# A change to a kernel

A Trainium2 kernel in Tile for eight cores. Each change is traced through the code before it is run; then its result is given, and at the end why.

## The inputs

From the reference program:

~~~python
kernel_name = 'mk_flamingo_gated_d1_seqx_r4_c33102'
~~~

The reference program's inputs, by name, type and shape, before any split over the cores:

~~~text
x: bfloat16 [4, 1024, 256]
ctx_1024: bfloat16 [4, 154, 256]
g_xattn: bfloat16 [1]
g_ffn: bfloat16 [1]
L0_xattn_w_sim: bfloat16 [768]
L0_xattn_b_sim: bfloat16 [1]
L0_xattn_W_qv: bfloat16 [1024, 256]
L0_xattn_b_qv: bfloat16 [256]
L0_ffn_w_gate: bfloat16 [768, 256]
L0_ffn_w_up: bfloat16 [768, 256]
L0_ffn_w_down: bfloat16 [256, 768]
~~~

## The kernel

This version passes the check below. Lines that stand in the diff are not repeated here, as marked.

~~~python
from concourse import bass, mybir
from concourse.masks import make_identity
F32 = mybir.dt.float32
BF = mybir.dt.bfloat16
FP16 = mybir.dt.float16
I16 = mybir.dt.int16
U16 = mybir.dt.uint16
# ... lines 8 to 14 stand in the diff
    return {
        "x": (("core_a", "core_b"), "hbm", None),
        "ctx_1024": (("core_a", "core_b"), None, None),
        "L0_ffn_w_gate": (ALL, None),
        "L0_ffn_w_up": (ALL, None),
        "L0_ffn_w_down": (ALL, None),
# ... lines 21 to 343 stand in the diff
~~~

## The check

Each version is built for the chip and then run in the instruction-level simulator with its race detector on. The run must end, and the outputs must be finite and agree with the reference within bounds. A version can fail by a data race, a semaphore race, a deadlock, NaN or inf, wrong values, a read of memory that it has not written, or a refusal by the build. The simulator fills memory that was never written with NaN and refuses most reads of bytes that still belong to an earlier tile. Tile gives a tile its slot at its first write; tiles of one tag take their slots in the order in which the code first writes them, while other ready work may be reordered; a deadlock over slots is found when the kernel is built.

## Change 1, to the kernel above

~~~diff
--- before.py
+++ after.py
@@ -8,7 +8,9 @@
 ALU = mybir.AluOpType
 AX = mybir.AxisListType
 ACTF = mybir.ActivationFunctionType
+ET = mybir.EngineType
 QMAX = 32767.0
+RND = 12582912.0
 GROUP = [list(range(8))]
 ALL = ("core_a", "core_b", "hbm")
 def input_shard_spec():
@@ -21,323 +23,419 @@
     }
 def kernel(tc, ins, outs):
     nc = tc.nc
-    out = outs[0]
-    V, S, G, PE = nc.vector, nc.scalar, nc.gpsimd, nc.tensor
     with (
         tc.sbuf_pool(name="const", bufs=1) as cp,
         tc.sbuf_pool(name="work", bufs=1) as wp,
         tc.psum_pool(name="ps", bufs=1) as pp,
+        tc.manual_schedule(engines={ET.PE, ET.Activation, ET.DVE, ET.Pool, ET.SP}),
     ):
-        x = wp.tile([128, 4, 256], BF, name="x")
-        nc.sync.dma_start(out=x[:], in_=ins["x"][0].rearrange("(p t) d -> p t d", t=4))
-        dec = cp.tile([77, 2, 256], BF, name="dec")
-        nc.scalar.dma_start(out=dec[:], in_=ins["ctx_1024"][0].rearrange("(p a) d -> p a d", a=2))
-        wsim = cp.tile([6, 128], BF, name="wsim")
-        nc.sync.dma_start(out=wsim[:], in_=ins["L0_xattn_w_sim"].rearrange("(k p) -> k p", p=128))
-        wgu = cp.tile([96, 2, 256], BF, name="wgu")
-        nc.scalar.dma_start(out=wgu[:, 0, :], in_=ins["L0_ffn_w_up"][:, :])
-        nc.sync.dma_start(out=wgu[:, 1, :], in_=ins["L0_ffn_w_gate"][:, :])
-        wdn = cp.tile([64, 384], BF, name="wdn")
-        for g2 in range(2):
-            nc.scalar.dma_start(out=wdn[g2 * 32:(g2 + 1) * 32, :], in_=ins["L0_ffn_w_down"][:, g2 * 384:(g2 + 1) * 384])
-        W = cp.tile([128, 8, 256], BF, name="W")
-        nc.sync.dma_start(out=W[:], in_=ins["L0_xattn_W_qv"].rearrange("(k p) n -> p k n", p=128))
-        gsc = cp.tile([128, 2], BF, name="gsc")
-        G.dma_start(out=gsc[:, 0:1], in_=ins["g_xattn"].rearrange("(o f) -> o f", o=1).broadcast_to([128, 1]))
-        G.dma_start(out=gsc[:, 1:2], in_=ins["g_ffn"].rearrange("(o f) -> o f", o=1).broadcast_to([128, 1]))
-        bsim = cp.tile([1, 1], BF, name="bsim")
-        G.dma_start(out=bsim[:], in_=ins["L0_xattn_b_sim"].rearrange("(o f) -> o f", o=1))
-        bqv = cp.tile([1, 256], BF, name="bqv")
-        G.dma_start(out=bqv[:], in_=ins["L0_xattn_b_qv"].rearrange("(o f) -> o f", o=1))
-        ident = cp.tile([128, 128], BF, name="ident")
-        make_identity(nc, ident[:])
-        identh = cp.tile([128, 128], FP16, name="identh")
-        make_identity(nc, identh[:])
-        identf = cp.tile([128, 128], F32, name="identf")
-        make_identity(nc, identf[:])
-        ones = cp.tile([128, 128], BF, name="ones")
-        V.memset(ones[:], 1.0)
-        onesf = cp.tile([128, 128], F32, name="onesf")
-        V.memset(onesf[:], 1.0)
-        eps = cp.tile([128, 1], F32, name="eps")
-        V.memset(eps[:], 1e-5)
-        def ps(shape, dt, tag, name, bufs=1):
-            return pp.tile(shape, dt, tag=tag, name=name, bufs=bufs)
-        def bcast(src, F, name, dt=F32):
-            ev = wp.tile([128, 8, F], dt, name=f"ev_{name}")
-            with tc.collective(replica_groups=GROUP, shared_outs=[ev[:]], sems=1) as cc:
-                inc = cc.remote_dma_broadcast_einops(ev[:], src, remote_sem=cc.sems[0], repeat="R p f -> S p R f")
-                cc.wait_inc(cc.sems[0], inc, acquire=[ev[:]])
-            return ev
-        def allpart_max(ml, k, name):
-            bp = ps([128, k, 128], F32, "small", f"bp_{name}")
-            for i in range(k):
-                PE.matmul(bp[:, i, :], ml[:, i:i + 1].broadcast_to([128, 128]), identf[:], start=True, stop=True)
-            r = wp.tile([128, k], F32, name=f"apm_{name}")
-            V.tensor_reduce(out=r[:], in_=bp[:], op=ALU.max, axis=AX.X)
-            return r
-        def gmax(ml, k, name):
-            r = allpart_max(ml, k, name)
-            ev = bcast(r[:], k, name)
-            g = wp.tile([128, k], F32, name=f"gm_{name}")
-            V.tensor_reduce(out=g[:], in_=ev[:].rearrange("p r k -> p k r"), op=ALU.max, axis=AX.X)
-            return g
-        def scales(g, k, name):
-            s = wp.tile([128, k], F32, name=f"s_{name}")
-            V.tensor_scalar(out=s[:], in0=g[:], scalar1=1.0 / QMAX, scalar2=1e-12, op0=ALU.mult, op1=ALU.max)
-            rs = wp.tile([128, k], F32, name=f"rs_{name}")
-            V.reciprocal(out=rs[:], in_=s[:])
-            return s, rs
-        def absmax_tree(src, n, name):
-            r = wp.tile([128, 1], F32, name=f"trm_{name}")
-            V.tensor_reduce(out=r[:], in_=src, op=ALU.max, axis=AX.X, apply_absolute_value=True)
-            return r
-        th = cp.tile([128, 2], F32, name="th")
-        S.activation(out=th[:], in_=gsc[:], func=ACTF.Exp, scale=2.0)
-        V.tensor_scalar(out=th[:], in0=th[:], scalar1=1.0, scalar2=None, op0=ALU.add)
-        V.reciprocal(out=th[:], in_=th[:])
-        V.tensor_scalar(out=th[:], in0=th[:], scalar1=-2.0, scalar2=1.0, op0=ALU.mult, op1=ALU.add)
-        def layernorm(src, dst, name):
-            st = wp.tile([128, 4, 6], F32, name=f"st_{name}")
-            mv = wp.tile([128, 4, 2], F32, name=f"mv_{name}")
-            for t in range(4):
-                V.bn_stats(out=st[:, t, :], in_=src[:, t, :])
-                V.bn_aggr(out=mv[:, t, :], in_=st[:, t, :])
-            rstd = wp.tile([128, 4], F32, name=f"rstd_{name}")
-            S.activation(out=rstd[:], in_=mv[:, :, 1], func=ACTF.Ln, bias=eps[:, 0:1])
-            S.activation(out=rstd[:], in_=rstd[:], func=ACTF.Exp, scale=-0.5)
-            for t in range(4):
-                V.tensor_scalar(out=dst[:, t, :], in0=src[:, t, :], scalar1=mv[:, t, 0:1], scalar2=rstd[:, t:t + 1],
-                                op0=ALU.subtract, op1=ALU.mult)
+        ev = {}
+        for n in ("x", "g", "u", "g2", "o"):
+            ev[n] = wp.tile([128, 9, 1], F32, name=f"ev_{n}")
+        evp = wp.tile([128, 8, 4], F32, name="evp")
+        wall = wp.tile([128, 8, 576], BF, name="wall")
+        every = wp.tile([128, 8, 4, 256], BF, name="every")
+        body(tc, nc, ins, outs[0], cp, wp, pp, ev, evp, wall, every)
+def body(tc, nc, ins, out, cp, wp, pp, ev, evp, wall, every):
+    V, S, G, PE = nc.vector, nc.scalar, nc.gpsimd, nc.tensor
+    shared = [e[:, 0:8, :] for e in ev.values()] + [evp[:], wall[:], every[:]]
+    def ps(shape, dt, tag, name):
+        return pp.tile(shape, dt, tag=tag, name=name, bufs={"b": 3, "t": 2}[tag])
+    x = wp.tile([128, 4, 256], BF, name="x")
+    xin = ins["x"][0].rearrange("(p t) d -> p t d", t=4)
+    dec = cp.tile([77, 2, 256], BF, name="dec")
+    wsim = cp.tile([6, 128], BF, name="wsim")
+    wgu = cp.tile([96, 2, 256], BF, name="wgu")
+    wdn = cp.tile([64, 384], BF, name="wdn")
+    W = cp.tile([128, 8, 256], BF, name="W")
+    gsc = cp.tile([128, 2], BF, name="gsc")
+    bsim = cp.tile([1, 1], BF, name="bsim")
+    bqv = cp.tile([1, 256], BF, name="bqv")
+    nc.sync.dma_start(out=x[:, 0:2, :], in_=xin[:, 0:2, :])
+    S.dma_start(out=dec[:], in_=ins["ctx_1024"][0].rearrange("(p a) d -> p a d", a=2))
+    nc.sync.dma_start(out=x[:, 2:4, :], in_=xin[:, 2:4, :])
+    S.dma_start(out=wsim[:], in_=ins["L0_xattn_w_sim"].rearrange("(k p) -> k p", p=128))
+    S.preload_act_table_set("natural_log_exp_and_others")
+    nc.sync.dma_start(out=bsim[:], in_=ins["L0_xattn_b_sim"].rearrange("(o f) -> o f", o=1))
+    nc.sync.dma_start(out=wgu[:, 0, :], in_=ins["L0_ffn_w_up"][:, :])
+    nc.sync.dma_start(out=wgu[:, 1, :], in_=ins["L0_ffn_w_gate"][:, :])
+    nc.sync.dma_start(out=W[:], in_=ins["L0_xattn_W_qv"].rearrange("(k p) n -> p k n", p=128))
+    for a in range(2):
+        nc.sync.dma_start(out=wdn[a * 32:(a + 1) * 32, :], in_=ins["L0_ffn_w_down"][:, a * 384:(a + 1) * 384])
+    nc.sync.dma_start(out=bqv[:], in_=ins["L0_xattn_b_qv"].rearrange("(o f) -> o f", o=1))
+    nc.sync.dma_start(out=gsc[:, 0:1], in_=ins["g_xattn"].rearrange("(o f) -> o f", o=1).broadcast_to([128, 1]))
+    nc.sync.dma_start(out=gsc[:, 1:2], in_=ins["g_ffn"].rearrange("(o f) -> o f", o=1).broadcast_to([128, 1]))
+    identf = cp.tile([128, 128], F32, name="identf")
+    make_identity(nc, identf[:])
+    ident = cp.tile([128, 128], BF, name="ident")
+    identh = cp.tile([128, 128], FP16, name="identh")
+    ones = cp.tile([128, 256], BF, name="ones")
+    V.memset(ones[:], 1.0)
+    eps = cp.tile([128, 1], F32, name="eps")
+    V.memset(eps[:], 1e-5)
+    V.tensor_copy(out=ident[:], in_=identf[:])
+    V.memset(ev["x"][:, 8, :], QMAX * 1e-12)
+    pid = V.partition_id()
+    fill = ps([128, 512], F32, "b", "fill0")
+    def warm(n, w=256):
+        for _ in range(n):
+            PE.matmul(fill[:, 0:w], ones[:, 0:128], ones[:, 0:w], start=True, stop=True)
+    with tc.collective(replica_groups=GROUP, shared_outs=shared, sems=11) as cc:
+        semi = {n: cc.sems[k] for k, n in enumerate(("pair", "w", "x", "g", "u", "g2", "o", "y0", "y1", "y2", "y3"))}
+        def send(dst, src, n):
+            return cc.remote_dma_broadcast_einops(dst, src, remote_sem=semi[n], repeat="R p f -> S p R f")
+        def arrive(n, inc, dst):
+            cc.wait_inc(semi[n], inc, acquire=[dst])
+        st = wp.tile([128, 4, 6], F32, name="st")
+        mv = wp.tile([128, 4, 2], F32, name="mv")
+        rstd = wp.tile([128, 4], F32, name="rstd")
         enc = wp.tile([128, 4, 256], BF, name="enc")
-        layernorm(x, enc, "a")
-        encT = wp.tile([128, 2, 4, 128], BF, name="encT")
-        for h in range(2):
-            tp = ps([128, 2, 2, 128], BF, "tp", f"tpe{h}", bufs=2)
-            for t2 in range(2):
-                for dt in range(2):
-                    PE.transpose(tp[:, dt, t2, :], enc[:, 2 * h + t2, dt * 128:(dt + 1) * 128], ident[:])
-            (V.tensor_copy if h == 0 else S.copy)(out=encT[:, :, 2 * h:2 * h + 2, :], in_=tp[:])
+        encT = wp.tile([128, 2, 2, 2, 128], BF, name="encT")
+        decT = cp.tile([128, 2, 2, 77], BF, name="decT")
         wsT = cp.tile([128, 6], F32, name="wsT")
         w2T = cp.tile([128, 2], BF, name="w2T")
-        tpw = ps([128, 6], BF, "small", "tpw")
+        GT = cp.tile([128, 2, 154], BF, name="GT")
+        crow = cp.tile([1, 154], FP16, name="crow")
+        warm(10)
+        tpw = ps([128, 6], BF, "t", "tpw")
+        tpc = ps([128, 2, 2, 78], BF, "t", "tpc")
         PE.transpose(tpw[:], wsim[:], ident[0:6, 0:6])
-        V.tensor_copy(out=wsT[:], in_=tpw[:])
-        V.tensor_copy(out=w2T[:], in_=tpw[:, 2:4])
-        tpc = ps([128, 2, 2, 78], BF, "tp", "tpc", bufs=2)
         for dt in range(2):
             for a in range(2):
                 PE.transpose(tpc[:, dt, a, 0:77], dec[:, a, dt * 128:(dt + 1) * 128], ident[0:77, 0:77])
-        decT = cp.tile([128, 2, 2, 77], BF, name="decT")
-        V.tensor_copy(out=decT[:], in_=tpc[:, :, :, 0:77])
-        GT = cp.tile([128, 2, 154], BF, name="GT")
-        for dt in range(2):
-            V.tensor_scalar(out=GT[:, dt, :], in0=decT[:, dt].rearrange("p a j -> p (a j)"),
+        for h in range(2):
+            for t in (2 * h, 2 * h + 1):
+                V.bn_stats(out=st[:, t, :], in_=x[:, t, :])
+                V.bn_aggr(out=mv[:, t, :], in_=st[:, t, :])
+            if h == 0:
+                V.tensor_copy(out=wsT[:], in_=tpw[:])
+                S.copy(out=decT[:], in_=tpc[:, :, :, 0:77])
+                S.copy(out=w2T[:], in_=tpw[:, 2:4])
+            r = rstd[:, 2 * h:2 * h + 2]
+            S.activation(out=r, in_=mv[:, 2 * h:2 * h + 2, 1], func=ACTF.Ln, bias=eps[:, 0:1])
+            S.activation(out=r, in_=r, func=ACTF.Exp, scale=-0.5)
+        for dt in range(2):
+            G.tensor_scalar(out=GT[:, dt, :], in0=decT[:, dt].rearrange("p a j -> p (a j)"),
                             scalar1=wsT[:, 4 + dt:5 + dt], scalar2=wsT[:, dt:dt + 1], op0=ALU.mult, op1=ALU.add)
-        crow_ps = ps([1, 154], F32, "small", "crow_ps")
-        for dt in range(2):
-            PE.matmul(crow_ps[:], w2T[:, dt:dt + 1], decT[:, dt].rearrange("p a j -> p (a j)"), start=dt == 0, stop=dt == 1)
-        crow = cp.tile([1, 154], FP16, name="crow")
-        V.tensor_scalar(out=crow[:], in0=crow_ps[:], scalar1=bsim[:, 0:1], scalar2=None, op0=ALU.add)
+        crow_ps = ps([1, 154], F32, "t", "crow_ps")
+        PE.matmul(crow_ps[:], bsim[:], ones[0:1, 0:154], start=True, stop=False)
+        for dt in range(2):
+            PE.matmul(crow_ps[:], w2T[:, dt:dt + 1], decT[:, dt].rearrange("p a j -> p (a j)"), start=False, stop=dt == 1)
+        S.copy(out=crow[:], in_=crow_ps[:])
+        warm(4)
+        sp = ps([128, 2, 512], F32, "b", "sim")
         nmx = wp.tile([128, 4], F32, name="nmx")
         ssum = wp.tile([128, 4], F32, name="ssum")
         rsum = wp.tile([128, 4], F32, name="rsum")
         A = wp.tile([128, 4, 2, 77], BF, name="A")
-        ATall = wp.tile([77, 2, 4, 128], BF, name="ATall")
-        for h in range(2):
-            sp = ps([128, 2, 154], F32, "sim", f"sim{h}", bufs=2)
+        AT = wp.tile([77, 2, 2, 2, 128], BF, name="AT")
+        def norm(h):
+            for t in (2 * h, 2 * h + 1):
+                V.tensor_scalar(out=enc[:, t, :], in0=x[:, t, :], scalar1=mv[:, t, 0:1], scalar2=rstd[:, t:t + 1],
+                                op0=ALU.subtract, op1=ALU.mult)
+        def encode(h):
+            tp = ps([128, 2, 2, 128], BF, "t", f"tpe{h}")
+            for t2 in range(2):
+                for dt in range(2):
+                    PE.transpose(tp[:, dt, t2, :], enc[:, 2 * h + t2, dt * 128:(dt + 1) * 128], ident[:])
+            S.copy(out=encT[:, h], in_=tp[:])
+        def simil(h):
+            for t2 in range(2):
+                o = sp[:, h, t2 * 154:(t2 + 1) * 154]
+                PE.matmul(o, ones[0:1, 0:128], crow[:], start=True, stop=False)
+                for dt in range(2):
+                    PE.matmul(o, encT[:, h, dt, t2, :], GT[:, dt, :], start=False, stop=dt == 1)
+        norm(0)
+        norm(1)
+        V.tensor_copy(out=identh[:], in_=identf[:])
+        encode(0)
+        encode(1)
+        simil(0)
+        simil(1)
+        def absmax_blocks(src, np_, nb, name):
+            am = cp.tile([np_, nb], F32, name=f"am_{name}")
+            V.tensor_reduce(out=am[:], in_=src.rearrange("p (b k) -> p b k", k=32), op=ALU.max, axis=AX.X,
+                            apply_absolute_value=True)
+            sc = cp.tile([np_, nb], F32, name=f"sc_{name}")
+            V.tensor_scalar(out=sc[:], in0=am[:], scalar1=1.0 / 7.0, scalar2=1e-12, op0=ALU.mult, op1=ALU.max)
+            V.tensor_scalar(out=am[:], in0=am[:], scalar1=7e-12, scalar2=None, op0=ALU.max)
+            V.reciprocal(out=am[:], in_=am[:])
+            V.tensor_scalar(out=am[:], in0=am[:], scalar1=7.0, scalar2=None, op0=ALU.mult)
+            return am, sc
+        def dequant(src, am, sc, np_, nb, dst, name):
+            q = cp.tile([np_, nb, 32], F32, name=f"q_{name}")
+            G.tensor_tensor(out=q[:], in0=src.rearrange("p (b k) -> p b k", k=32),
+                            in1=am[:].unsqueeze(2).broadcast_to([np_, nb, 32]), op=ALU.mult)
+            G.tensor_scalar(out=q[:], in0=q[:], scalar1=RND, scalar2=RND, op0=ALU.add, op1=ALU.subtract)
+            G.tensor_tensor(out=dst.rearrange("p (b k) -> p b k", k=32), in0=q[:],
+                            in1=sc[:].unsqueeze(2).broadcast_to([np_, nb, 32]), op=ALU.mult)
+        wguq = cp.tile([96, 512], BF, name="wguq")
+        wdnq = cp.tile([64, 384], BF, name="wdnq")
+        amg, scg = absmax_blocks(wgu[:].rearrange("p a k -> p (a k)"), 96, 16, "gu")
+        dequant(wgu[:].rearrange("p a k -> p (a k)"), amg, scg, 96, 16, wguq[:], "gu")
+        nmn = wp.tile([128, 1], F32, name="nmn")
+        pay = wp.tile([128, 4], F32, name="pay")
+        be = wp.tile([128, 4], BF, name="be")
+        for h in range(2):
+            V.tensor_reduce(out=nmx[:, 2 * h:2 * h + 2], in_=sp[:, h, 0:308].rearrange("p (t j) -> p t j", t=2),
+                            op=ALU.max, axis=AX.X, negate=True)
             for t2 in range(2):
                 t = 2 * h + t2
-                PE.matmul(sp[:, t2, :], ones[0:1, :], crow[:], start=True, stop=False)
-                for dt in range(2):
-                    PE.matmul(sp[:, t2, :], encT[:, dt, t, :], GT[:, dt, :], start=False, stop=dt == 1)
-            V.tensor_reduce(out=nmx[:, 2 * h:2 * h + 2], in_=sp[:], op=ALU.max, axis=AX.X, negate=True)
-            for t2 in range(2):
-                t = 2 * h + t2
-                S.activation(out=A[:, t].rearrange("p a j -> p (a j)"), in_=sp[:, t2, :], func=ACTF.Exp,
-                             bias=nmx[:, t:t + 1], accum_out=ssum[:, t:t + 1])
-            V.reciprocal(out=rsum[:, 2 * h:2 * h + 2], in_=ssum[:, 2 * h:2 * h + 2])
-            tpa = ps([77, 2, 2, 128], BF, "tp", f"tpa{h}", bufs=2)
-            for t2 in range(2):
-                t = 2 * h + t2
-                V.tensor_scalar(out=A[:, t], in0=A[:, t], scalar1=rsum[:, t:t + 1], scalar2=None, op0=ALU.mult)
-                for a in range(2):
-                    PE.transpose(tpa[:, a, t2, :], A[:, t, a, :], ident[:])
-            S.copy(out=ATall[:, :, 2 * h:2 * h + 2, :], in_=tpa[:])
-        nmn = wp.tile([128, 1], F32, name="nmn")
+                S.activation(out=A[:, t].rearrange("p a j -> p (a j)"), in_=sp[:, h, t2 * 154:(t2 + 1) * 154],
+                             func=ACTF.Exp, bias=nmx[:, t:t + 1], accum_out=ssum[:, t:t + 1])
         V.tensor_reduce(out=nmn[:], in_=nmx[:], op=ALU.min, axis=AX.X)
-        mx1 = wp.tile([128, 1], F32, name="mx1")
-        V.tensor_scalar(out=mx1[:], in0=nmn[:], scalar1=-1.0, scalar2=None, op0=ALU.mult)
-        pay = wp.tile([128, 4], F32, name="pay")
-        lm = allpart_max(mx1, 1, "lm")
-        V.tensor_copy(out=pay[:, 0:1], in_=lm[:])
-        be = wp.tile([128, 4], BF, name="be")
-        nlm = wp.tile([128, 1], F32, name="nlm")
-        V.tensor_scalar(out=nlm[:], in0=lm[:], scalar1=-1.0, scalar2=None, op0=ALU.mult)
-        S.activation(out=be[:], in_=nmx[:], func=ACTF.Exp, scale=-1.0, bias=nlm[:, 0:1])
-        vz = ps([128, 4], F32, "small", "vz")
+        D1 = wp.tile([77, 2, 256], BF, name="D1")
+        d1p = ps([77, 2, 256], F32, "t", "d1p")
+        for a in range(2):
+            PE.matmul(d1p[:, a, :], ones[0:1, 0:77], bqv[:], start=True, stop=False)
+            for dt in range(2):
+                PE.matmul(d1p[:, a, :], decT[:, dt, a, :], W[:, 2 + dt, :], start=False, stop=dt == 1)
+        yp = ps([128, 4, 256], F32, "b", "yp")
+        lmp = ps([128, 128], F32, "t", "lmp")
+        PE.transpose(lmp[:], nmn[:, 0:1].broadcast_to([128, 128]), identf[:])
+        V.tensor_reduce(out=pay[:, 0:1], in_=lmp[:], op=ALU.min, axis=AX.X)
+        S.activation(out=be[:], in_=nmx[:], func=ACTF.Exp, scale=-1.0, bias=pay[:, 0:1])
+        S.copy(out=D1[:], in_=d1p[:])
+        for t in range(4):
+            for dt in range(2):
+                PE.matmul(yp[:, t, :], encT[:, t // 2, dt, t % 2, :], W[:, dt, :], start=dt == 0, stop=False)
+        vz = ps([128, 4], F32, "t", "vz")
         for dt in range(2):
             for t in range(4):
                 PE.matmul(vz[:, dt:dt + 1], enc[:, t, dt * 128:(dt + 1) * 128], be[:, t:t + 1], start=t == 0, stop=t == 3)
         for t in range(4):
-            PE.matmul(vz[:, 2:3], ones[:], be[:, t:t + 1], start=t == 0, stop=t == 3)
+            PE.matmul(vz[:, 2:3], ones[:, 0:128], be[:, t:t + 1], start=t == 0, stop=t == 3)
+        def normA(h):
+            V.reciprocal(out=rsum[:, 2 * h:2 * h + 2], in_=ssum[:, 2 * h:2 * h + 2])
+            for t in (2 * h, 2 * h + 1):
+                V.tensor_scalar(out=A[:, t], in0=A[:, t], scalar1=rsum[:, t:t + 1], scalar2=None, op0=ALU.mult)
+        normA(0)
         V.tensor_copy(out=pay[:, 1:4], in_=vz[:, 0:3])
-        evp = bcast(pay[:], 4, "pair")
-        pid = nc.vector.partition_id()
+        inc_pair = send(evp[:], pay[:], "pair")
+        normA(1)
+        for h in range(2):
+            tpa = ps([77, 2, 2, 128], BF, "t", f"tpa{h}")
+            for t2 in range(2):
+                for a in range(2):
+                    PE.transpose(tpa[:, a, t2, :], A[:, 2 * h + t2, a, :], ident[:])
+            S.copy(out=AT[:, h], in_=tpa[:])
+        hp = ps([128, 2, 512], F32, "b", "hp")
+        hqT = wp.tile([128, 2, 2, 256], BF, name="hqT")
+        prT = wp.tile([128, 2, 2, 2, 128], BF, name="prT")
+        for h in range(2):
+            for dt in range(2):
+                for a in range(2):
+                    PE.matmul(hp[:, h, dt * 256:(dt + 1) * 256], dec[:, a, dt * 128:(dt + 1) * 128],
+                              AT[:, h, a].rearrange("p t r -> p (t r)"), start=a == 0, stop=a == 1)
+            S.copy(out=hqT[:, h].rearrange("p e r -> p (e r)"), in_=hp[:, h])
+            V.tensor_tensor(out=prT[:, h].rearrange("p e t r -> p (e t r)"), in0=hqT[:, h].rearrange("p e r -> p (e r)"),
+                            in1=encT[:, h].rearrange("p e t r -> p (e t r)"), op=ALU.mult)
+        for t in range(4):
+            for a in range(2):
+                PE.matmul(yp[:, t, :], AT[:, t // 2, a, t % 2, :], D1[:, a, :], start=False, stop=False)
+        arrive("pair", inc_pair, evp[:])
         pr = wp.tile([128, 2, 4], F32, name="pr")
         V.tensor_copy(out=pr[:], in_=evp[:, bass.ds(pid // 2 * 2, 2), :])
         nm2 = wp.tile([128, 1], F32, name="nm2")
-        V.tensor_reduce(out=nm2[:], in_=pr[:, :, 0], op=ALU.max, axis=AX.X, negate=True)
+        V.tensor_reduce(out=nm2[:], in_=pr[:, :, 0], op=ALU.min, axis=AX.X)
         w2 = wp.tile([128, 2], F32, name="w2")
-        S.activation(out=w2[:], in_=pr[:, :, 0], func=ACTF.Exp, bias=nm2[:, 0:1])
+        S.activation(out=w2[:], in_=pr[:, :, 0], func=ACTF.Exp, scale=-1.0, bias=nm2[:, 0:1])
         cmb = wp.tile([128, 3], F32, name="cmb")
         V.tensor_scalar(out=cmb[:], in0=pr[:, 0, 1:4], scalar1=w2[:, 0:1], scalar2=None, op0=ALU.mult)
         V.scalar_tensor_tensor(out=cmb[:], in0=pr[:, 1, 1:4], scalar=w2[:, 1:2], in1=cmb[:], op0=ALU.mult, op1=ALU.add)
         rz = wp.tile([128, 1], F32, name="rz")
         V.reciprocal(out=rz[:], in_=cmb[:, 2:3])
-        hc = wp.tile([128, 2], F32, name="hc")
-        V.tensor_scalar(out=hc[:], in0=cmb[:, 0:2], scalar1=rz[:, 0:1], scalar2=None, op0=ALU.mult)
-        Wp = wp.tile([128, 2, 256], BF, name="Wp")
-        for dt in range(2):
-            V.scalar_tensor_tensor(out=Wp[:, dt, :], in0=W[:, 6 + dt, :], scalar=hc[:, dt:dt + 1], in1=W[:, dt, :],
-                                   op0=ALU.mult, op1=ALU.add)
-        hqT = wp.tile([128, 2, 512], BF, name="hqT")
-        prT = wp.tile([128, 2, 512], BF, name="prT")
-        for dt in range(2):
-            hp = ps([128, 512], F32, "big", f"hp{dt}", bufs=3)
-            for a in range(2):
-                PE.matmul(hp[:], dec[:, a, dt * 128:(dt + 1) * 128], ATall[:, a].rearrange("p t r -> p (t r)"),
-                          start=a == 0, stop=a == 1)
-            S.copy(out=hqT[:, dt, :], in_=hp[:])
-            V.tensor_tensor(out=prT[:, dt, :], in0=hqT[:, dt, :], in1=encT[:, dt].rearrange("p t r -> p (t r)"), op=ALU.mult)
-        x1 = wp.tile([128, 4, 256], F32, name="x1")
-        for h in range(2):
-            yp = ps([128, 2, 256], F32, "big", f"yp{h}", bufs=3)
-            for t2 in range(2):
-                t = 2 * h + t2
-                o = yp[:, t2, :]
-                PE.matmul(o, ones[0:1, :], bqv[:], start=True, stop=False)
-                for dt in range(2):
-                    PE.matmul(o, hqT[:, dt, t * 128:(t + 1) * 128], W[:, 2 + dt, :], start=False, stop=False)
-                for dt in range(2):
-                    PE.matmul(o, prT[:, dt, t * 128:(t + 1) * 128], W[:, 4 + dt, :], start=False, stop=False)
-                for dt in range(2):
-                    PE.matmul(o, encT[:, dt, t, :], Wp[:, dt, :], start=False, stop=dt == 1)
-            V.scalar_tensor_tensor(out=x1[:, 2 * h:2 * h + 2, :], in0=yp[:], scalar=th[:, 0:1], in1=x[:, 2 * h:2 * h + 2, :],
-                                   op0=ALU.mult, op1=ALU.add)
-        def dequant(src, np_, nb, dst, name):
-            v = src.rearrange("p (b k) -> p b k", k=32)
-            am = cp.tile([np_, nb], F32, name=f"am_{name}")
-            V.tensor_reduce(out=am[:], in_=v, op=ALU.max, axis=AX.X, apply_absolute_value=True)
-            V.tensor_scalar(out=am[:], in0=am[:], scalar1=1.0 / 7.0, scalar2=1e-12, op0=ALU.mult, op1=ALU.max)
-            ra = cp.tile([np_, nb], F32, name=f"ra_{name}")
-            V.reciprocal(out=ra[:], in_=am[:])
-            q = cp.tile([np_, nb, 32], mybir.dt.int8, name=f"q_{name}")
-            V.tensor_tensor(out=q[:], in0=v, in1=ra[:].unsqueeze(2).broadcast_to([np_, nb, 32]), op=ALU.mult)
-            V.tensor_tensor(out=dst.rearrange("p (b k) -> p b k", k=32), in0=q[:],
-                            in1=am[:].unsqueeze(2).broadcast_to([np_, nb, 32]), op=ALU.mult)
-        wguq = cp.tile([96, 512], BF, name="wguq")
-        dequant(wgu[:].rearrange("p a k -> p (a k)"), 96, 16, wguq[:], "gu")
-        wdnq = cp.tile([64, 384], BF, name="wdnq")
-        dequant(wdn[:], 64, 12, wdnq[:], "dn")
+        Wd = wp.tile([128, 2, 256], BF, name="Wd")
+        for dt in range(2):
+            V.tensor_scalar(out=Wd[:, dt, :], in0=W[:, 6 + dt, :], scalar1=cmb[:, dt:dt + 1], scalar2=rz[:, 0:1],
+                            op0=ALU.mult, op1=ALU.mult)
+        for t in range(4):
+            for dt in range(2):
+                PE.matmul(yp[:, t, :], prT[:, t // 2, dt, t % 2, :], W[:, 4 + dt, :], start=False, stop=False)
+            for dt in range(2):
+                PE.matmul(yp[:, t, :], encT[:, t // 2, dt, t % 2, :], Wd[:, dt, :], start=False, stop=dt == 1)
+        th = cp.tile([128, 2], F32, name="th")
+        S.activation(out=th[:], in_=gsc[:], func=ACTF.Exp, scale=2.0)
+        G.tensor_scalar(out=th[:], in0=th[:], scalar1=1.0, scalar2=None, op0=ALU.add)
+        V.reciprocal(out=th[:], in_=th[:])
+        G.tensor_scalar(out=th[:], in0=th[:], scalar1=-2.0, scalar2=1.0, op0=ALU.mult, op1=ALU.add)
+        amd, scd = absmax_blocks(wdn[:], 64, 12, "dn")
+        dequant(wdn[:], amd, scd, 64, 12, wdnq[:], "dn")
         mine = cp.tile([128, 576], BF, name="mine")
-        tpg = ps([128, 4, 96], BF, "tp", "tpg", bufs=2)
+        tpg = ps([128, 4, 96], BF, "t", "tpg")
         for c in range(4):
             PE.transpose(tpg[:, c, :], wguq[:, c * 128:(c + 1) * 128], ident[0:96, 0:96])
-        V.tensor_copy(out=mine[:, 0:384], in_=tpg[:].rearrange("p c i -> p (c i)"))
-        tpd = ps([128, 3, 64], BF, "tp", "tpd", bufs=2)
-        for c in range(3):
-            PE.transpose(tpd[:, c, :], wdnq[:, c * 128:(c + 1) * 128], ident[0:64, 0:64])
-        V.tensor_copy(out=mine[:, 384:576].rearrange("p (g c h) -> p c g h", g=2, c=3),
-                      in_=tpd[:].rearrange("p c (g h) -> p c g h", g=2))
-        wall = bcast(mine[:], 576, "w", BF)
-        wT = cp.tile([128, 4, 8, 96], BF, name="wT")
-        for c in range(4):
-            G.tensor_copy(out=wT[:, c], in_=wall[:, :, c * 96:(c + 1) * 96])
-        wTf = wT[:].rearrange("p c r i -> p c (r i)")
+        S.copy(out=mine[:, 0:384], in_=tpg[:].rearrange("p c i -> p (c i)"))
+        tpd = ps([128, 3, 64], BF, "t", "tpd")
+        wv = wdnq[:].rearrange("p (r b k) -> p b r k", r=4, b=3)
+        for b in range(3):
+            PE.transpose(tpd[:, b, :], wv[:, b], ident[0:64, 0:64])
+        S.copy(out=mine[:, 384:576].rearrange("p (a b h) -> p b a h", a=2, b=3),
+               in_=tpd[:].rearrange("p b (a h) -> p b a h", a=2))
+        inc_w = send(wall[:], mine[:], "w")
+        x1 = wp.tile([128, 4, 256], F32, name="x1")
+        s1 = wp.tile([128, 4], F32, name="s1")
+        nmean = wp.tile([128, 4], F32, name="nmean")
+        ssq = wp.tile([128, 4], F32, name="ssq")
+        rst2 = wp.tile([128, 4], F32, name="rst2")
+        junk = wp.tile([128, 256], BF, name="junk")
         x2 = wp.tile([128, 4, 256], FP16, name="x2")
-        layernorm(x1, x2, "b")
-        mlx = absmax_tree(x2[:].rearrange("p t d -> p (t d)"), 1024, "x")
-        x2T = wp.tile([128, 2, 4, 128], FP16, name="x2T")
-        for h in range(2):
-            tp = ps([128, 2, 2, 128], FP16, "tp", f"tpx{h}", bufs=2)
+        x2T = wp.tile([128, 2, 2, 2, 128], FP16, name="x2T")
+        ml = wp.tile([128, 2], F32, name="mlx")
+        for h in range(2):
+            for t in (2 * h, 2 * h + 1):
+                V.scalar_tensor_tensor(out=x1[:, t, :], in0=yp[:, t, :], scalar=th[:, 0:1], in1=x[:, t, :],
+                                       op0=ALU.mult, op1=ALU.add, accum_out=s1[:, t:t + 1])
+                V.tensor_scalar(out=nmean[:, t:t + 1], in0=s1[:, t:t + 1], scalar1=-1.0 / 256, scalar2=None, op0=ALU.mult)
+                S.activation(out=junk[:], in_=x1[:, t, :], func=ACTF.Square, bias=nmean[:, t:t + 1],
+                             accum_out=ssq[:, t:t + 1])
+            r = rst2[:, 2 * h:2 * h + 2]
+            S.activation(out=r, in_=ssq[:, 2 * h:2 * h + 2], func=ACTF.Ln, scale=1.0 / 256, bias=eps[:, 0:1])
+            S.activation(out=r, in_=r, func=ACTF.Exp, scale=-0.5)
+        for h in range(2):
+            for t in (2 * h, 2 * h + 1):
+                V.tensor_scalar(out=x2[:, t, :], in0=x1[:, t, :], scalar1=nmean[:, t:t + 1], scalar2=rst2[:, t:t + 1],
+                                op0=ALU.add, op1=ALU.mult)
+            V.tensor_reduce(out=ml[:, h:h + 1], in_=x2[:, 2 * h:2 * h + 2, :].rearrange("p t d -> p (t d)"), op=ALU.max,
+                            axis=AX.X, apply_absolute_value=True)
+            tp = ps([128, 2, 2, 128], FP16, "t", f"tpx{h}")
             for t2 in range(2):
                 for dt in range(2):
                     PE.transpose(tp[:, dt, t2, :], x2[:, 2 * h + t2, dt * 128:(dt + 1) * 128], identh[:])
-            S.copy(out=x2T[:, :, 2 * h:2 * h + 2, :], in_=tp[:])
-        sx, rsx = scales(gmax(mlx, 1, "x"), 1, "x")
+            S.copy(out=x2T[:, h], in_=tp[:])
+        def spread(m, name):
+            bp = ps([128, 128], F32, "t", f"bp_{name}")
+            PE.transpose(bp[:], m.broadcast_to([128, 128]), identf[:])
+            r = wp.tile([128, 1], F32, name=f"lm_{name}")
+            V.tensor_reduce(out=r[:], in_=bp[:], op=ALU.max, axis=AX.X)
+            return send(ev[name][:, 0:8, :], r[:], name)
+        gm = {}
+        def gather(name, inc):
+            arrive(name, inc, ev[name][:, 0:8, :])
+            g = wp.tile([128, 1], F32, name=f"gm_{name}")
+            V.tensor_reduce(out=g[:], in_=ev[name][:, :, 0], op=ALU.max, axis=AX.X)
+            r = wp.tile([128, 1], F32, name=f"r_{name}")
+            V.reciprocal(out=r[:], in_=g[:])
+            gm[name] = (g, r)
+            return g, r
+        V.tensor_reduce(out=ml[:, 0:1], in_=ml[:], op=ALU.max, axis=AX.X)
+        inc = spread(ml[:, 0:1], "x")
+        fill = ps([128, 512], F32, "b", "fill1")
+        warm(16)
+        arrive("w", inc_w, wall[:])
+        gx, rx = gather("x", inc)
         xi = wp.tile([128, 2, 512], I16, name="xi")
         xq = wp.tile([128, 2, 512], FP16, name="xq")
         for dt in range(2):
-            V.tensor_scalar(out=xi[:, dt, :], in0=x2T[:, dt].rearrange("p t r -> p (t r)"), scalar1=rsx[:, 0:1], scalar2=None, op0=ALU.mult)
-            V.tensor_copy(out=xq[:, dt, :], in_=xi[:, dt, :])
+            V.tensor_scalar(out=xi[:, dt].rearrange("p (h r) -> p h r", h=2), in0=x2T[:, :, dt].rearrange("p h t r -> p h (t r)"),
+                            scalar1=rx[:, 0:1], scalar2=QMAX, op0=ALU.mult, op1=ALU.mult)
+        S.copy(out=xq[:, 0, :], in_=xi[:, 0, :])
+        V.tensor_copy(out=xq[:, 1, :], in_=xi[:, 1, :])
+        S.preload_act_table_set("sigmoid_and_others")
+        for n in ("g", "u"):
+            G.tensor_scalar(out=ev[n][:, 8, :], in0=rx[:], scalar1=QMAX * QMAX * 1e-12, scalar2=None, op0=ALU.mult)
         ug = wp.tile([128, 2, 6, 512], BF, name="ug")
-        n = 0
-        for i in range(6):
-            for a in range(2):
-                up = ps([128, 512], F32, "big", f"ug{i}{a}", bufs=3)
-                for dt in range(2):
-                    PE.matmul(up[:], wTf[:, 2 * a + dt, i * 128:(i + 1) * 128], xq[:, dt, :], start=dt == 0, stop=dt == 1)
-                if n % 3 == 2:
-                    V.tensor_scalar(out=ug[:, a, i, :], in0=up[:], scalar1=sx[:, 0:1], scalar2=None, op0=ALU.mult)
-                else:
-                    S.activation(out=ug[:, a, i, :], in_=up[:], func=ACTF.Copy, scale=sx[:, 0:1])
-                n += 1
-        mug = wp.tile([128, 2], F32, name="mug")
-        for a in range(2):
-            r = absmax_tree(ug[:, a].rearrange("p i r -> p (i r)"), 3072, f"ug{a}")
-            V.tensor_copy(out=mug[:, a:a + 1], in_=r[:])
-        sug, rsug = scales(gmax(mug, 2, "ug"), 2, "ug")
+        mm = wp.tile([128, 2, 3], F32, name="mm")
+        mg = wp.tile([128, 2], F32, name="mg")
+        incs = {}
+        for kind in (1, 0):
+            for c in range(3):
+                up = ps([128, 1024], F32, "b", f"ug{kind}{c}")
+                for k in range(2):
+                    a, b = divmod(2 * c + k, 3)
+                    for dt in range(2):
+                        lo = (2 * kind + dt) * 96 + 32 * b
+                        PE.matmul(up[:, k * 512:(k + 1) * 512], wall[:, 4 * a:4 * a + 4, lo:lo + 32], xq[:, dt, :],
+                                  start=dt == 0, stop=dt == 1)
+                S.copy(out=ug[:, kind, 2 * c:2 * c + 2].rearrange("p i r -> p (i r)"), in_=up[:])
+                V.tensor_reduce(out=mm[:, kind, c:c + 1], in_=up[:], op=ALU.max, axis=AX.X, apply_absolute_value=True)
+            V.tensor_reduce(out=mg[:, kind:kind + 1], in_=mm[:, kind, :], op=ALU.max, axis=AX.X)
+            incs[kind] = spread(mg[:, kind:kind + 1], "ug"[1 - (kind == 0)])
+            if kind == 1:
+                pass
+        gg, rg = gather("g", incs[1])
+        sg = wp.tile([128, 1], F32, name="sg")
+        V.scalar_tensor_tensor(out=sg[:], in0=gg[:], scalar=gx[:, 0:1], in1=ones[:, 0:1], op0=ALU.mult, op1=ALU.mult)
+        V.tensor_scalar(out=sg[:], in0=sg[:], scalar1=1.0 / (QMAX * QMAX), scalar2=None, op0=ALU.mult)
         gi = wp.tile([128, 6, 512], I16, name="gi")
         ui = wp.tile([128, 6, 512], I16, name="ui")
-        sg = wp.tile([128, 6, 512], FP16, name="sg")
+        sgm = wp.tile([128, 6, 512], FP16, name="sgm")
         si = wp.tile([128, 6, 512], U16, name="si")
         g2 = wp.tile([128, 6, 512], BF, name="g2")
-        for i in range(6):
-            V.tensor_scalar(out=gi[:, i], in0=ug[:, 1, i], scalar1=rsug[:, 1:2], scalar2=None, op0=ALU.mult)
-            S.activation(out=sg[:, i], in_=gi[:, i], func=ACTF.Sigmoid, scale=sug[:, 1:2])
-            V.tensor_scalar(out=si[:, i], in0=sg[:, i], scalar1=65536.0, scalar2=65535.0, op0=ALU.mult, op1=ALU.min)
-            V.tensor_tensor(out=g2[:, i], in0=gi[:, i], in1=si[:, i], op=ALU.mult)
-        for i in range(6):
-            S.activation(out=ui[:, i], in_=ug[:, 0, i], func=ACTF.Copy, scale=rsug[:, 0:1])
-        m2 = absmax_tree(g2[:].rearrange("p i r -> p (i r)"), 3072, "g2")
-        gm2 = gmax(m2, 1, "g2")
-        c1 = wp.tile([128, 1], F32, name="c1")
-        V.tensor_scalar(out=c1[:], in0=sug[:, 1:2], scalar1=1.0 / 65536.0, scalar2=None, op0=ALU.mult)
-        gr = wp.tile([128, 1], F32, name="gr")
-        V.tensor_tensor(out=gr[:], in0=gm2[:], in1=c1[:], op=ALU.mult)
-        s2, rs2 = scales(gr, 1, "g2")
-        k2 = wp.tile([128, 1], F32, name="k2")
-        V.tensor_tensor(out=k2[:], in0=rs2[:], in1=c1[:], op=ALU.mult)
+        m2 = wp.tile([128, 3], F32, name="m2")
+        def c2(t, c):
+            return t[:, 2 * c:2 * c + 2].rearrange("p i r -> p (i r)")
+        def gq(c):
+            V.tensor_scalar(out=c2(gi, c), in0=c2(ug[:, 1], c), scalar1=rg[:, 0:1], scalar2=QMAX, op0=ALU.mult, op1=ALU.mult)
+            S.activation(out=c2(sgm, c), in_=c2(gi, c), func=ACTF.Sigmoid, scale=sg[:, 0:1])
+        def gmul(c):
+            V.tensor_scalar(out=c2(si, c), in0=c2(sgm, c), scalar1=65536.0, scalar2=65535.0, op0=ALU.mult, op1=ALU.min)
+            V.tensor_tensor(out=c2(g2, c), in0=c2(gi, c), in1=c2(si, c), op=ALU.mult)
+            V.tensor_reduce(out=m2[:, c:c + 1], in_=c2(g2, c), op=ALU.max, axis=AX.X, apply_absolute_value=True)
+        gq(0)
+        gq(1)
+        gmul(0)
+        gq(2)
+        gmul(1)
+        gu, ru = gather("u", incs[0])
+        ruq = wp.tile([128, 1], F32, name="ruq")
+        G.tensor_scalar(out=ruq[:], in0=ru[:], scalar1=QMAX, scalar2=None, op0=ALU.mult)
+        for c in range(3):
+            S.activation(out=c2(ui, c), in_=c2(ug[:, 0], c), func=ACTF.Copy, scale=ruq[:, 0:1])
+        gmul(2)
+        isg = wp.tile([128, 1], F32, name="isg")
+        V.reciprocal(out=isg[:], in_=sg[:])
+        G.tensor_scalar(out=ev["g2"][:, 8, :], in0=isg[:], scalar1=QMAX * 1e-12 * 65536.0, scalar2=None, op0=ALU.mult)
+        mg2 = wp.tile([128, 1], F32, name="mg2")
+        V.tensor_reduce(out=mg2[:], in_=m2[:], op=ALU.max, axis=AX.X)
+        inc = spread(mg2[:], "g2")
+        su = wp.tile([128, 1], F32, name="su")
+        G.tensor_tensor(out=su[:], in0=gu[:], in1=gx[:], op=ALU.mult)
+        G.tensor_scalar(out=su[:], in0=su[:], scalar1=1.0 / (QMAX * QMAX), scalar2=None, op0=ALU.mult)
+        su2 = wp.tile([128, 1], F32, name="su2")
+        G.tensor_tensor(out=su2[:], in0=su[:], in1=sg[:], op=ALU.mult)
+        G.tensor_scalar(out=su2[:], in0=su2[:], scalar1=1.0 / (65536.0 * QMAX), scalar2=None, op0=ALU.mult)
+        gg2, rg2 = gather("g2", inc)
+        su3 = wp.tile([128, 1], F32, name="su3")
+        G.tensor_tensor(out=su3[:], in0=gg2[:], in1=su2[:], op=ALU.mult)
         g2i = wp.tile([128, 6, 512], I16, name="g2i")
         o = wp.tile([128, 6, 512], BF, name="o")
-        for i in range(6):
-            V.tensor_scalar(out=g2i[:, i], in0=g2[:, i], scalar1=k2[:, 0:1], scalar2=None, op0=ALU.mult)
-            V.tensor_tensor(out=o[:, i], in0=g2i[:, i], in1=ui[:, i], op=ALU.mult)
-        mo = absmax_tree(o[:].rearrange("p i r -> p (i r)"), 3072, "o")
-        gmo = gmax(mo, 1, "o")
-        c2 = wp.tile([128, 1], F32, name="c2")
-        V.tensor_tensor(out=c2[:], in0=s2[:], in1=sug[:, 0:1], op=ALU.mult)
-        go = wp.tile([128, 1], F32, name="go")
-        V.tensor_tensor(out=go[:], in0=gmo[:], in1=c2[:], op=ALU.mult)
-        s3, rs3 = scales(go, 1, "o")
-        k3 = wp.tile([128, 1], F32, name="k3")
-        V.tensor_tensor(out=k3[:], in0=rs3[:], in1=c2[:], op=ALU.mult)
+        mo = wp.tile([128, 3], F32, name="mo")
+        for c in range(3):
+            V.tensor_scalar(out=c2(g2i, c), in0=c2(g2, c), scalar1=rg2[:, 0:1], scalar2=QMAX, op0=ALU.mult, op1=ALU.mult)
+            V.tensor_tensor(out=c2(o, c), in0=c2(g2i, c), in1=c2(ui, c), op=ALU.mult)
+            V.tensor_reduce(out=mo[:, c:c + 1], in_=c2(o, c), op=ALU.max, axis=AX.X, apply_absolute_value=True)
+        is3 = wp.tile([128, 1], F32, name="is3")
+        V.reciprocal(out=is3[:], in_=su3[:])
+        G.tensor_scalar(out=ev["o"][:, 8, :], in0=is3[:], scalar1=QMAX * 1e-12, scalar2=None, op0=ALU.mult)
+        fsc = wp.tile([128, 1], F32, name="fsc")
+        G.tensor_tensor(out=fsc[:], in0=su3[:], in1=th[:, 1:2], op=ALU.mult)
+        G.tensor_scalar(out=fsc[:], in0=fsc[:], scalar1=1.0 / QMAX, scalar2=None, op0=ALU.mult)
+        mo1 = wp.tile([128, 1], F32, name="mo1")
+        V.tensor_reduce(out=mo1[:], in_=mo[:], op=ALU.max, axis=AX.X)
+        inc = spread(mo1[:], "o")
+        fill = ps([128, 512], F32, "b", "fill2")
+        warm(12)
+        go, ro = gather("o", inc)
         fs = wp.tile([128, 1], F32, name="fs")
-        V.tensor_tensor(out=fs[:], in0=s3[:], in1=th[:, 1:2], op=ALU.mult)
+        G.tensor_tensor(out=fs[:], in0=go[:], in1=fsc[:], op=ALU.mult)
         oi = wp.tile([128, 6, 512], I16, name="oi")
-        oq = wp.tile([128, 6, 512], FP16, name="oq")
-        for i in range(6):
-            V.tensor_scalar(out=oi[:, i], in0=o[:, i], scalar1=k3[:, 0:1], scalar2=None, op0=ALU.mult)
-            V.tensor_copy(out=oq[:, i], in_=oi[:, i])
+        oq = wp.tile([128, 4, 6, 128], FP16, name="oq")
         y = wp.tile([128, 4, 256], BF, name="y")
-        for t in range(4):
-            dp = ps([128, 256], F32, "big", f"dp{t}", bufs=3)
+        outv = out[:, :, :].rearrange("b (h p t) d -> p (b h) t d", h=2, t=4)
+        dps = []
+        for t in range(4):
+            sl = slice(t * 128, (t + 1) * 128)
+            V.tensor_scalar(out=oi[:, :, sl], in0=o[:, :, sl], scalar1=ro[:, 0:1], scalar2=QMAX, op0=ALU.mult, op1=ALU.mult)
+            (V.tensor_copy if t % 2 == 0 else S.copy)(out=oq[:, t], in_=oi[:, :, sl])
+            dp = ps([128, 256], F32, "b" if t % 2 else "t", f"dp{t}")
             for i in range(6):
-                PE.matmul(dp[:], oq[:, i, t * 128:(t + 1) * 128], wall[:, :, 384 + 32 * i:384 + 32 * (i + 1)],
-                          start=i == 0, stop=i == 5)
-            V.scalar_tensor_tensor(out=y[:, t, :], in0=dp[:], scalar=fs[:, 0:1], in1=x1[:, t, :], op0=ALU.mult, op1=ALU.add)
-        every = bcast(y[:].rearrange("p t d -> p (t d)"), 1024, "y", BF)
-        for r in range(8):
-            nc.sync.dma_start(out=out[r // 2, (r % 2) * 512:(r % 2) * 512 + 512].rearrange("(p t) d -> p t d", t=4),
-                              in_=every[:, r, :].rearrange("p (t d) -> p t d", t=4))
+                PE.matmul(dp[:], oq[:, t, i, :], wall[:, :, 384 + 32 * i:384 + 32 * (i + 1)], start=i == 0, stop=i == 5)
+            dps.append(dp)
+        pend = []
+        for t in range(4):
+            V.scalar_tensor_tensor(out=y[:, t, :], in0=dps[t][:], scalar=fs[:, 0:1], in1=x1[:, t, :], op0=ALU.mult, op1=ALU.add)
+            pend.append(send(every[:, :, t, :], y[:, t, :], f"y{t}"))
+        for t in range(4):
+            arrive(f"y{t}", pend[t], every[:, :, t, :])
+            nc.sync.dma_start(out=outv[:, :, t, :], in_=every[:, :, t, :])
~~~

### Trace

1. Hunks in order.
- The header adds `ET` and `RND`.
- `kernel` now uses `tc.manual_schedule` over five engines. It allocates `ev` tiles of [128, 9, 1], plus `evp`, `wall` and `every`, before calling `body`.
- PSUM has two tags: "b" (3 slots) and "t" (2 slots).
- Loads move to SP and ACT, and `warm` matmuls write `fill`.
- One collective carries eleven semaphores.
- The first layernorm, `GT`, `crow` and the similarity are regrouped.
- `absmax_blocks` and `dequant` go partly to Pool and round with `RND`.
- `yp` becomes one [128, 4, 256] F32 tile accumulated in stages: `W[0:2]`, then `D1`, then `prT` and `Wd`.
- The second layernorm uses `accum_out` sums.
- The weight gather, gate/up, quantisation, down projection and output are regrouped, with four `y` sends.

2. PSUM space. The largest "b" tile is `sp` / `yp` / `hp` / `up`, at 1024 F32 = 4096 bytes = 2 banks. Three slots take 6 banks. The largest "t" tile is `d1p`, at 512 F32 = 1 bank, so two slots take 2 banks. The sum is 8 of 8, which fits.

3. Can slot reuse on "b" deadlock in fixed order? First writes run `fill0`, `sim`, `yp`, `hp`, `fill1`, `ug10`, and so on.
- `hp` needs the slot of `fill0`, whose last use, `warm(4)`, stands earlier.
- `fill1` takes the slot of `sim`, last read by the `ACTF.Exp` activations, also earlier.
- `ug10` takes the slot of `hp`, last read by the `S.copy` into `hqT`, and `ug11` that of `yp`, last read when `x1` is formed.
- At the end `fill2`, `dp1` and `dp3` occupy three slots.

Every release precedes the new first write in the text.

4. The same question for "t". `tpw` and `tpc` are read before `crow_ps` and `tpe0`. `vz` takes the slot of `lmp`, read by the `V.tensor_reduce` into `pay[:, 0:1]`, and `tpa0` that of `d1p`, read by `S.copy(out=D1[:], in_=d1p[:])`. That copy sits after `be`, which needs `lmp`, and `lmp` is written before `vz`. `tpa0` and `tpa1` follow the reads of `d1p` and `vz`. `dp0` and `dp2` fill two slots, and the preceding `bp_o` is read inside `spread`. No cycle appears.

5. Are the ninth columns of `ev` written before `ev[name][:, :, 0]` is read? "x" comes from the `V.memset`, "g" and "u" from the Pool loop after `rx`, "g2" from `isg`, and "o" from `is3`. Each precedes its own `gather`. The name `"ug"[1 - (kind == 0)]` gives "g" for kind 1 and "u" for kind 0, so `incs[1]` belongs to "g". Each semaphore carries one send, so no wait can be met by another stream.

6. Weight indices. For i = 4, `divmod(4, 3)` gives (1, 1): ranks 4 to 7, rows 32 to 63 of each 96. With kind 1, dt 0, `lo` = 192 + 32 = 224, in the gate chunk c = 2. On the down side `wv` orders `p b r k`, so tile b puts partition r*32+k against column `384 + 32*(a*3+b)`. The two hidden orders agree.

7. Engine legality. Pool's operands (`GT`, `q`, `th`, small scalars) are all in SBUF. Each Vector instruction with a PSUM input has only one PSUM tensor: `yp` with `x` in SBUF, and `dps[t]` with `x1`. Sign conventions hold: `pay[:, 0]` is minus the maximum, `be` adds it, and `nm2` takes the minimum. The bias `bqv` enters through `D1`, and the rows of `A` sum to one across both a, so it is counted once.

8. Accumulation groups sharing a bank. `sp`, `d1p`, `vz` and `hp` each finish one column group before the next `start=True` in the same bank. `crow_ps` has one group. These close.

9. `yp` differs. One t takes 256 F32 = 1024 bytes, so t = 0, 1 share one bank and t = 2, 3 the other. The opening loop is `PE.matmul(yp[:, t, :], ..., W[:, dt, :], start=dt == 0, stop=False)`. Trips:
- t=0, dt=0: start clears the first bank's bits and writes columns 0-255.
- t=0, dt=1: adds there.
- t=1, dt=0: start again, same bank, same 128 partitions. The Trainium skill's PSUM page says `first_mm` clears the bits of the whole 2 KiB bank on the quadrants written, not only the addressed columns. Data in 0-255 stays, but its bits are now clear.
- t=1, dt=1: adds in 256-511.
- t=2 and t=3 repeat this on the second bank.

10. Does a later matmul repair or expose that? Next comes `PE.matmul(yp[:, t, :], AT[...], D1[:, a, :], start=False, stop=False)`. At t=0, a=0 the bits of columns 0-255 are clear, so the matmul overwrites and sets them; a=1 adds. The partial `encT @ W[0:2]` of t=0 is gone. At t=1 the bits are set, so it adds correctly. At t=2 the loss repeats, and t=3 is right. The `prT` and `Wd` stages then add onto the damaged sums. The same PSUM page describes exactly this case as wrong numbers with no error raised.

11. Could reordering rescue it? TensorE matmuls complete in program order, and the order is fixed, so the loss happens on every run and core. The missing term is a full 256-wide projection of the normalised `enc`, in half the token rows. It enters `x1 = yp * th + x`, then the second layernorm and the output. Only a near-zero gate `g_xattn` would hide it; its drawn value is not printed.

12. Smaller question: `mm` is taken from F32 `up` while `ug` is rounded to BF16, so `gi` may reach about 32767 * (1 + 1/256), past int16. The Trainium skill does not say whether that conversion saturates. This stays a minor doubt, later than step 10.

13. Weighing. Space, slots, semaphores and written bytes close. The certain loss is in `yp`: the start of t=1 (and t=3) clears its neighbour's open group. Values stay finite, so the forecast is a mismatch with the reference. The remaining doubts are the gate's size and the simulator's granularity of clearing.

Verdict before the run: it gives wrong values (chance of passing: 30 in 100).

### Result

The version was refused by the build.

~~~text
AssertionError: matmul: the stationary operand (lhsT) lowers to [[384, 64], [96, 4], [1, 32]], which must be a [K, M] pattern with exactly one free dimension (got 3 dims including the partition dim); slice or rearrange lhsT so its free dims merge (the compiler back end: "RHS AP can only have one free dimension")
~~~

## Trying a fix

The message names a stationary operand: 64 partitions at row step 384, then [96, 4] and [1, 32]. That is `wv[:, b]`, a view of `wdnq`, whose four runs of 32 columns lie 96 apart and cannot merge; `PE.transpose` takes it as lhsT. The change's new hidden order brought it in. The gate/up operand `wall[:, 4 * a:4 * a + 4, lo:lo + 32]` repeats the slip, with runs 576 apart. Each stationary operand needs one free dimension, and both sides need one hidden order. Rank-major order gives contiguous `wdnq` chunks; only the gathered gate/up weights then need packing, in `wT` after arrival. Separately, steps 9 and 10 hold: t=1 and t=3 clear their neighbours' open sums, so only the first group of each `yp` bank may start.

~~~diff
--- before.py
+++ after.py
@@ -199,5 +199,5 @@
         for t in range(4):
             for dt in range(2):
-                PE.matmul(yp[:, t, :], encT[:, t // 2, dt, t % 2, :], W[:, dt, :], start=dt == 0, stop=False)
+                PE.matmul(yp[:, t, :], encT[:, t // 2, dt, t % 2, :], W[:, dt, :], start=dt == 0 and t % 2 == 0, stop=False)
         vz = ps([128, 4], F32, "t", "vz")
         for dt in range(2):
@@ -268,7 +268,6 @@
         S.copy(out=mine[:, 0:384], in_=tpg[:].rearrange("p c i -> p (c i)"))
         tpd = ps([128, 3, 64], BF, "t", "tpd")
-        wv = wdnq[:].rearrange("p (r b k) -> p b r k", r=4, b=3)
         for b in range(3):
-            PE.transpose(tpd[:, b, :], wv[:, b], ident[0:64, 0:64])
+            PE.transpose(tpd[:, b, :], wdnq[:, b * 128:(b + 1) * 128], ident[0:64, 0:64])
         S.copy(out=mine[:, 384:576].rearrange("p (a b h) -> p b a h", a=2, b=3),
                in_=tpd[:].rearrange("p b (a h) -> p b a h", a=2))
@@ -324,4 +323,8 @@
         warm(16)
         arrive("w", inc_w, wall[:])
+        wT = cp.tile([128, 4, 8, 96], BF, name="wT")
+        for c in range(4):
+            G.tensor_copy(out=wT[:, c], in_=wall[:, :, c * 96:(c + 1) * 96])
+        wTf = wT[:].rearrange("p c r i -> p c (r i)")
         gx, rx = gather("x", inc)
         xi = wp.tile([128, 2, 512], I16, name="xi")
@@ -343,8 +346,7 @@
                 up = ps([128, 1024], F32, "b", f"ug{kind}{c}")
                 for k in range(2):
-                    a, b = divmod(2 * c + k, 3)
+                    i = 2 * c + k
                     for dt in range(2):
-                        lo = (2 * kind + dt) * 96 + 32 * b
-                        PE.matmul(up[:, k * 512:(k + 1) * 512], wall[:, 4 * a:4 * a + 4, lo:lo + 32], xq[:, dt, :],
+                        PE.matmul(up[:, k * 512:(k + 1) * 512], wTf[:, 2 * kind + dt, i * 128:(i + 1) * 128], xq[:, dt, :],
                                   start=dt == 0, stop=dt == 1)
                 S.copy(out=ug[:, kind, 2 * c:2 * c + 2].rearrange("p i r -> p (i r)"), in_=up[:])
~~~

Every stationary operand now has one free dimension, and tile i holds hidden rows 128i to 128i + 127 on both sides. `wT` adds 6144 bytes per partition, which SBUF can hold, and its Pool copies stand after the "x" send, so they hold no send they depend on. The `yp` flags keep all four sums. Code after the refused transpose has not yet been built, and the int16 rounding doubt of step 12 remains, so a hidden second fault is possible. Chance of passing: 66 in 100.

The patched version stopped with an error in the simulator.

~~~text
concourse.bass_interp.WorkerFailure: Worker process crashed during simulation: 1 (exit code 1), 2 (exit code 1), 4 (exit code 1), 5 (exit code 1), 6 (exit code 1), 7 (exit code 1), 8 (exit code 1)
Worker 1 raised RuntimeError: I-363: start=False matmul into yp_274 outside an open accumulation group in that PSUM bank (none started, already stopped, or the data belongs to another group): missing start=True?
(The other workers' errors are in this exception's `raised`, and on stderr.)
~~~

### A second try, on top of the first

The first fault is gone: the build accepted the operands. The new stop shows that the first patch fell short on `yp`. The message refuses a `start=False` matmul into `yp_274` with no open group for it in the bank. Patched, t=0 and t=1 shared one bank and one start. The t=1, dt=0 matmul then entered columns 256-511, where nothing had started, and the final `stop=dt == 1` of t=0 would close the bank before t=1's last four matmuls. The message does not say which of these is I-363, and the change's own two starts would drop sums. Interleaved groups need separate banks if each is to keep its own start and stop on the same partitions. Two "b" tiles of [128, 2, 512] F32 give each t its own bank, start and stop, and keep the staged order; the second tile can follow `fill0`, and `hp` can follow `sim`.

~~~diff
--- before.py
+++ after.py
@@ -191,5 +191,6 @@
             for dt in range(2):
                 PE.matmul(d1p[:, a, :], decT[:, dt, a, :], W[:, 2 + dt, :], start=False, stop=dt == 1)
-        yp = ps([128, 4, 256], F32, "b", "yp")
+        yb = [ps([128, 2, 512], F32, "b", f"yp{h}") for h in range(2)]
+        yp = [yb[t // 2][:, t % 2, 0:256] for t in range(4)]
         lmp = ps([128, 128], F32, "t", "lmp")
         PE.transpose(lmp[:], nmn[:, 0:1].broadcast_to([128, 128]), identf[:])
@@ -199,5 +200,5 @@
         for t in range(4):
             for dt in range(2):
-                PE.matmul(yp[:, t, :], encT[:, t // 2, dt, t % 2, :], W[:, dt, :], start=dt == 0 and t % 2 == 0, stop=False)
+                PE.matmul(yp[t], encT[:, t // 2, dt, t % 2, :], W[:, dt, :], start=dt == 0, stop=False)
         vz = ps([128, 4], F32, "t", "vz")
         for dt in range(2):
@@ -233,5 +234,5 @@
         for t in range(4):
             for a in range(2):
-                PE.matmul(yp[:, t, :], AT[:, t // 2, a, t % 2, :], D1[:, a, :], start=False, stop=False)
+                PE.matmul(yp[t], AT[:, t // 2, a, t % 2, :], D1[:, a, :], start=False, stop=False)
         arrive("pair", inc_pair, evp[:])
         pr = wp.tile([128, 2, 4], F32, name="pr")
@@ -252,7 +253,7 @@
         for t in range(4):
             for dt in range(2):
-                PE.matmul(yp[:, t, :], prT[:, t // 2, dt, t % 2, :], W[:, 4 + dt, :], start=False, stop=False)
+                PE.matmul(yp[t], prT[:, t // 2, dt, t % 2, :], W[:, 4 + dt, :], start=False, stop=False)
             for dt in range(2):
-                PE.matmul(yp[:, t, :], encT[:, t // 2, dt, t % 2, :], Wd[:, dt, :], start=False, stop=dt == 1)
+                PE.matmul(yp[t], encT[:, t // 2, dt, t % 2, :], Wd[:, dt, :], start=False, stop=dt == 1)
         th = cp.tile([128, 2], F32, name="th")
         S.activation(out=th[:], in_=gsc[:], func=ACTF.Exp, scale=2.0)
@@ -284,5 +285,5 @@
         for h in range(2):
             for t in (2 * h, 2 * h + 1):
-                V.scalar_tensor_tensor(out=x1[:, t, :], in0=yp[:, t, :], scalar=th[:, 0:1], in1=x[:, t, :],
+                V.scalar_tensor_tensor(out=x1[:, t, :], in0=yp[t], scalar=th[:, 0:1], in1=x[:, t, :],
                                        op0=ALU.mult, op1=ALU.add, accum_out=s1[:, t:t + 1])
                 V.tensor_scalar(out=nmean[:, t:t + 1], in0=s1[:, t:t + 1], scalar1=-1.0 / 256, scalar2=None, op0=ALU.mult)
~~~

Each `yp` group now has a bank to itself from start to stop, so no other group can clear or close it. The "b" tag stays at three slots of two banks, 8 banks in all with "t". The reads of `sim` stand before `hp`, and both `yp` tiles are read before `fill1`, so no slot cycle is seen. The simulator has not yet run past this point; the int16 rounding doubt and the collectives remain untested. Chance of passing: 77 in 100.

The patched version passed the check.

The pass confirms the patches together for the check; neither mend ran alone, nor did the version run on a chip. They give up `wv`'s hidden order and bring back the Pool copies into `wT`. "Interleaved groups need separate banks" is too strong: on trn2 disjoint columns may share a bank if only its first matmul starts, so separate banks are more than a chip needs; the form that the simulator refused also had the final stop of t=0 before t=1's last four matmuls.

## Why change 1 failed

The rule comes from the message: a stationary operand has one free dimension. Before the change these lines kept it, by slicing `wdnq` in contiguous runs of 128 and by copying `wall` into `wT`, where "r i" merge. The moving operand is not held to this: `dp` reads `wall[:, :, 384 + 32 * i:384 + 32 * (i + 1)]` in two free dims, as the passing kernel does.

The second fault is in `yp`. The Trainium skill's PSUM page says that a start clears the written-bits of its whole bank, on the quadrants that it writes. The simulator adds here that a `start=False` matmul into `yp` needs an open group in its bank. Before the change each t ran from start to stop before the next t began, so no two groups were open together.

On a chip. The build refuses this version, so no program exists and nothing reaches a chip.

The trace in hindsight. Step 7 headed itself engine legality but examined only Pool and Vector. Step 6 handled both faulty operands and checked only that the hidden orders agree. They do, but the operands' dimensions were never written out, and the removed lines, with contiguous slices and Pool copies into `wT`, showed the contrast.

Steps 9 to 11 count the `yp` banks correctly, but that fault lies in what the program does once it runs, and the build ended before any run. The verdict of wrong values needed a program that was never built. The fault still had to be mended: the first try's flags, with t=0's stop before t=1's last four matmuls, were refused in the simulator, and the patched version gives each t its own bank. Step 13 called the `yp` loss certain without having closed operand legality.

To carry over. When a change drops a layout copy, or feeds a rearranged view to a matmul or transpose, write out the step and count of each free dim of the stationary operand and confirm that they merge into one. Agreement of the index order does not show this. When a change splits an accumulation into stages, list which groups are open in each bank at every start and stop.
